# A change to a kernel

A Trainium2 kernel in raw Bass. Each change is traced through the code before it is run; then its result is given, and at the end why.

## The inputs

From the reference program:

~~~python
kernel_name = 'mk_adaln_d1_jaxref_r8_b235f4'
_drawn_inputs = setup_inputs
def setup_inputs(seed: int=0):
    np.random.seed(seed)
    _w = jnp.asarray
    def _L0_attn_setup():
        import jax, jax.numpy as jnp
        import numpy as np
        DIM = 128
        HEADS = 16
        DIM_HEAD = 64
        key = jax.random.key(seed)
        ks = jax.random.split(key, 6)
        inner = HEADS * DIM_HEAD
        s = lambda fan_in: 1.0 / np.sqrt(fan_in)
        return {'x': jax.random.normal(ks[0], (4, 512, DIM), dtype=jnp.float32), 'W_qkv': jax.random.normal(ks[1], (DIM, inner * 3), dtype=jnp.float32) * s(DIM), 'W_f': jax.random.normal(ks[2], (DIM_HEAD, DIM_HEAD), dtype=jnp.float32) * s(DIM_HEAD), 'b_f': jax.random.normal(ks[3], (DIM_HEAD,), dtype=jnp.float32) * 0.01, 'W_out': jax.random.normal(ks[4], (inner, DIM), dtype=jnp.float32) * s(inner), 'b_out': jax.random.normal(ks[5], (DIM,), dtype=jnp.float32) * 0.01}
    _L0_attn_in = _L0_attn_setup()
    def _L0_ffn_setup():
        import jax, jax.numpy as jnp
        import numpy as np
        D_MODEL = 128
        D_FFN = 256
        N_EXPERTS = 8
        TOP_K = 2
        B, S = (2, 256)
        LN_EPS = 1e-05
        key = jax.random.key(seed)
        ks = jax.random.split(key, 6)
        scale = 0.02
        x = jax.random.normal(ks[0], (B, S, D_MODEL), dtype=jnp.float32)
        w_router = jax.random.normal(ks[1], (N_EXPERTS, D_MODEL), dtype=jnp.float32) * scale
        w_gate = jax.random.normal(ks[2], (N_EXPERTS, D_FFN, D_MODEL), dtype=jnp.float32) * scale
        w_up = jax.random.normal(ks[3], (N_EXPERTS, D_FFN, D_MODEL), dtype=jnp.float32) * scale
        w_down = jax.random.normal(ks[4], (N_EXPERTS, D_MODEL, D_FFN), dtype=jnp.float32) * scale
        ln_gamma = jnp.ones((D_MODEL,), dtype=jnp.float32)
        ln_beta = jnp.zeros((D_MODEL,), dtype=jnp.float32)
        return {'x': x, 'w_router': w_router, 'w_gate': w_gate, 'w_up': w_up, 'w_down': w_down, 'ln_gamma': ln_gamma, 'ln_beta': ln_beta}
    _L0_ffn_in = _L0_ffn_setup()
    _L0_c = _w((lambda *s: np.random.randn(*s).astype(np.float32) * 0.05)(4, 128))
    _L0_wmod = _w((lambda *s: np.random.randn(*s).astype(np.float32) * 0.05)(128, 6 * 128) * 128 ** (-0.5))
    _d = {'L0_attn_x': _L0_attn_in['x'], 'L0_attn_W_qkv': _L0_attn_in['W_qkv'], 'L0_attn_W_f': _L0_attn_in['W_f'], 'L0_attn_b_f': _L0_attn_in['b_f'], 'L0_attn_W_out': _L0_attn_in['W_out'], 'L0_attn_b_out': _L0_attn_in['b_out'], 'L0_ffn_w_router': _L0_ffn_in['w_router'], 'L0_ffn_w_gate': _L0_ffn_in['w_gate'], 'L0_ffn_w_up': _L0_ffn_in['w_up'], 'L0_ffn_w_down': _L0_ffn_in['w_down'], 'L0_ffn_ln_gamma': _L0_ffn_in['ln_gamma'], 'L0_ffn_ln_beta': _L0_ffn_in['ln_beta'], 'L0_c': _L0_c, 'L0_wmod': _L0_wmod}
    _x0 = _d['L0_attn_x']
    _d['L0_attn_x'] = jax.random.normal(jax.random.fold_in(jax.random.key(seed), 1), (4, 1024, 128), dtype=_x0.dtype)
    del _x0
    return _d
def setup_inputs(seed=0):
    import zlib
    import numpy as np
    out = dict(_drawn_inputs(seed))
    spreads = {'L0_ffn_ln_gamma': (1.0, 0.2), 'L0_ffn_ln_beta': (0.0, 0.324)}
    factors = {'L0_attn_W_f': 3.586, 'L0_attn_b_f': 8.0, 'L0_attn_b_out': 4.715}
    for name, (base, spread) in spreads.items():
        noise = np.random.default_rng([zlib.crc32(name.encode()), seed]).standard_normal(out[name].shape)
        drawn = base * np.exp(spread * noise) if base else spread * noise
        out[name] = jnp.asarray(drawn.astype(out[name].dtype))
    for name, factor in factors.items():
        out[name] = (out[name] * factor).astype(out[name].dtype)
    return out
~~~

## The kernel

This version passes the check below. Parts that the changes do not touch are left out, as marked.

~~~python
from contextlib import ExitStack
import concourse.bass as bass
from concourse import mybir
ALU = mybir.AluOpType
ACT = mybir.ActivationFunctionType
F32 = mybir.dt.float32
F32R = mybir.dt.float32r
BF16 = mybir.dt.bfloat16
U32 = mybir.dt.uint32
AX_X = mybir.AxisListType.X
P = 128
def build_block(nc, x, wqkv, wf, bf, wout, bout, wrouter, wgate, wup, wdown, gamma, beta, cond, wmod, out):
    B, N, C = x.shape
    D = wf.shape[0]
    INNER = wout.shape[0]
    H = INNER // D
    E, F, _ = wgate.shape
    T = N // P
    G = T // 4
    NJ = INNER // P
    S = (2 * N + E * (P - 1)) // P
    NQ = (S + 3) // 4
    W = -(-S // 8)
    EPS = 1e-5
# ... lines 25 to 27 left out
    with ctx:
        def sb(name, shape, dt=F32):
            return ctx.enter_context(nc.sbuf_tensor(name, shape, dt))
        def sem(name):
            return ctx.enter_context(nc.semaphore(name))
        ident = sb("ident", [P, P])
# ... lines 34 to 36 left out
        sel = sb("sel", [P, NJ, P], F32R)
        head_mask = sb("head_mask", [P, NJ, H])
        iota_e = sb("iota_e", [P, T, E])
        step128 = sb("step128", [P, E, T])
        before = sb("before", [P, E, E])
# ... lines 42 to 44 left out
        wqk_hi = sb("wqk_hi", [P, 2, INNER], F32R)
        wqk_lo = sb("wqk_lo", [P, 2, INNER], F32R)
        vo = sb("vo", [P, H, P])
# ... lines 48 to 51 left out
        bf_col = sb("bf_col", [P, 1])
# ... lines 53 to 58 left out
        q_act = sb("q_act", [P, G, NJ, 4 * P])
        flat = q_act[:, :, :, :].rearrange("p g j n -> p (g j n)")
# ... lines 61 to 75 left out
        x_sb = arena_x[:, 0:INNER].rearrange("p (t c) -> p t c", c=P)
        h_sb = arena_x[:, INNER:2 * INNER].rearrange("p (t c) -> p t c", c=P)
        ht_hi = sb("ht_hi", [P, T * P], F32R)
        ht_lo = sb("ht_lo", [P, T * P], F32R)
# ... lines 80 to 88 stand in the diff
        c_b = gt_sb[:, 0:B * P].rearrange("p (b c) -> p b c", c=P)
        qn = arena_a[:, 0:INNER].rearrange("p (a n) -> p a n", a=2)
# ... lines 91 to 96 left out
        norm_of = {}
# ... lines 98 to 113 left out
        over = sb("over", [P, E, T])
        n_tiles = sb("n_tiles", [P, E])
# ... lines 116 to 122 stand in the diff
        owners_i = sb("owners_i", [P, 2, W], U32)
        octal = sb("octal", [P, W, 8])
        slot = sb("slot", [P, T, E])
        slot_p = sb("slot_p", [P, T, E])
        slots = sb("slots", [P, 2 * T])
# ... lines 128 to 135 stand in the diff
        c_nat = hid[0:B, 1, P:2 * P]
        sign_b = gate[:, :, :].rearrange("p a (b c) -> p (a b) c", c=P)
        y1 = kf[:, 0, :].rearrange("p (t c) -> p t c", c=P)
        y2 = kf[:, 1, :].rearrange("p (t c) -> p t c", c=P)
        y = gt_sb[:, :].rearrange("p (t c) -> p t c", c=P)
        x_first = flat[:, 7168:8192].rearrange("p (t c) -> p t c", c=P)
        x2_end = x_sb
        hs_end = flat[:, 4096:4096 + S * P].rearrange("p (s c) -> p s c", c=P)
        bank = [ctx.enter_context(nc.psum_tensor(f"bank{i}", [P, 512], F32)) for i in range(8)]
# ... lines 145 to 152 left out
        sel_ready, c_wide = sem("sel_ready"), sem("c_wide")
        held = sem("held")
# ... lines 155 to 162 stand in the diff
            res_ready stored""".split()
        sm = {n: sem(n) for n in names}
# ... lines 165 to 170 stand in the diff
        def quad(q):
            return range(4 * q, min(4 * q + 4, S))
        block = ctx.enter_context(nc.Block())
        @block.sync
        def _(sp):
            sp.dma_start(wqkv_nat, wqkv).then_inc(in_qkv, 16)
            x_flat, out_flat = x.rearrange("b n c -> (b n c)"), out.rearrange("b n c -> (b n c)")
            sp.dma_start(x_first[:, :, :], x_flat[0:N * C].rearrange("(t p c) -> p t c", p=P, c=C)
                         ).then_inc(sm["x_in"], 16)
            sp.wait_ge(zeroed, 1)
            sp.wait_ge(wo_zeroed, 1)
            for s in range(2):
                lo, hi = s * D, (s + 1) * D
                sp.dma_start(wf_bd[lo:hi, lo:hi], wf).then_inc(in_heads, 16)
                sp.dma_start(wo_bd[lo:hi, :, s * P:(s + 1) * P],
                             wout.rearrange("(j s e) d -> s e j d", s=2, e=D)[s]).then_inc(in_heads, 16)
                sp.dma_start(bf_col[lo:hi, :], bf.rearrange("(e a) -> e a", a=1)).then_inc(in_rows, 16)
# ... lines 188 to 193 left out
            def load_x(b):
                at = bass.ds(b * (N * C), N * C)
                sp.dma_start(x_sb[:, :, :], x_flat[at].rearrange("(t p c) -> p t c", p=P, c=C)
                             ).then_inc(sm["x_in"], 16)
# ... lines 198 to 204 left out
            def store_rows(b):
                for q in range(NQ):
                    n = len(quad(q))
                    sp.wait_ge(sm["y_copied"], b * S + 4 * q + n)
                    sp.dma_start(rows_out[4 * q * P:(4 * q + n) * P, :].rearrange("(s p) c -> p s c", p=P),
                                 y_sb[:, 4 * q:4 * q + n, :]).then_inc(sm["y_stored"], 16)
# ... lines 211 to 215 left out
            def load_again(b):
                sp.wait_ge(sm["x_used"], b + 2)
                load_x(b)
            def step(b, prev):
# ... lines 220 to 227 stand in the diff
            load_again(0)
# ... lines 229 to 242 left out
        def _(pool):
            n = [0]
            def link(ins):
                n[0] += 1
                ins.then_inc(pool_chain, 1)
                pool.wait_ge(pool_chain, n[0])
# ... lines 249 to 278 left out
            def rsqrt(k, b):
                _, _, var_e, rstd, _ = norm_of[k]
# ... lines 281 to 339 left out
        def _(act):
# ... lines 341 to 355 left out
            for b in range(B):
                act.activation(c_b[:, b, :], c_t[:, b:b + 1].to_broadcast([P, P]), ACT.Copy).then_inc(c_wide, 1)
            job[0] = 1
            act.wait_ge(su_full, 2)
            act.activation(ga_col[:, :, 0], bank[1][:, 0:B], ACT.Copy).then_inc(su_act, 1)
# ... lines 361 to 363 left out
            for k in range(2 * B):
                half = mod[:, (k // 2) * 768 + (k % 2) * 384:(k // 2) * 768 + (k % 2) * 384 + 384]
                act.wait_ge(su_full, job[0] + 1)
                act.activation(half, bank[job[0] % 8][:, 0:384], ACT.Copy).then_inc(su_act, 1)
# ... lines 368 to 370 left out
            for k in range(4):
                evac(vo[:, 4 * k:4 * k + 4, :])
# ... lines 373 to 375 left out
                evac(wd[:, k * 512:k * 512 + 512])
# ... lines 377 to 383 stand in the diff
                for t in range(T):
                    ins = act.activation(dst[:, t, :], src[:, t, :], ACT.Identity, scale=rstd[:, t:t + 1],
                                         bias=shift_k[:, t:t + 1])
                ins.then_inc(sm[f"normed{k}"], 1)
            def keys(b, routed=None, combined=None):
                for i in range(2 * T):
                    act.wait_ge(sm["k_biased"], b * 2 * T + i + 1)
                    half = kf[:, (i // 2) % 2, (i % 2) * 512:(i % 2) * 512 + 512]
                    act.activation(half, half, ACT.Relu).then_inc(sm["k_relu"], 1)
# ... lines 393 to 400 left out
            def tokens_copied(b):
                for g in range(G):
                    act.wait_ge(sm["h2t_full"], b * G + g + 1)
                    act.activation(h2t[:, g * 512:g * 512 + 512], bank[6 + g][:, :], ACT.Copy
                                   ).then_inc(sm["h2t_copied"], 1)
# ... lines 406 to 422 stand in the diff
            def queries(b, combined=None):
                act.wait_ge(sm["g_done"], b * T + T)
                if combined is not None:
                    act.wait_ge(sm["res_ready"], combined + 1)
                for k in range(2):
# ... lines 428 to 441 stand in the diff
                    act.wait_ge(sm["ft_full"], b * NQ + q + 1)
                    if q >= 2:
# ... lines 444 to 452 stand in the diff
                            fhi(i // 4 + 1)
                        act.wait_ge(sm["gu_full"], b * S + i + 1)
                        if i >= 2:
                            act.wait_ge(sm["hid_ready"], b * S + i - 1)
                        act.activation(gate[:, i % 2, :], bank[i % 2][:, 0:F], ACT.Silu).then_inc(sm["silu_done"], 1)
                    if i >= 1:
                        act.wait_ge(sm["hidt_full"], b * S + i)
                        if i >= 3:
# ... lines 461 to 468 stand in the diff
                        gap_tanh(routed)
                    if combined is not None and i in (9, 10):
                        weigh(combined, i - 9)
            def weigh(b, g, end=0):
                act.wait_ge(sm["w_ready"], b + 1)
# ... lines 474 to 477 left out
            def attended(b, scattered=None, gathered_b=None):
                if scattered is not None:
                    act.wait_ge(sm["scattered"], scattered * (32 * T) + 32 * T)
                for g in range(G):
                    act.wait_ge(sm["out_done"], b * G * NJ + NJ * (g + 1))
                    act.activation(at_sb[:, g, :], bank[4 + g][:, :], ACT.Identity, scale=ga_now[:, 0:1],
                                   bias=ga_now[:, 1:2]).then_inc(sm["at_copied"], 1)
                    if gathered_b is not None:
                        weigh(gathered_b, g)
# ... lines 487 to 494 stand in the diff
            keys(1, 0)
            queries(1)
            with act.Fori(1, B - 1) as b:
                experts(b - 1, during=b)
# ... lines 499 to 506 stand in the diff
            experts(B - 1, combined=B - 2)
# ... lines 508 to 511 left out
        def _(dve):
            n = [0]
            def link(ins):
                n[0] += 1
                ins.then_inc(dve_chain, 1)
                dve.wait_ge(dve_chain, n[0])
            def rows(ap2d, k=T):
                return ap2d.unsqueeze(1).to_broadcast([P, k, P])
            def modrow(b, k):
                return rows(mod[:, bass.ds(b * (6 * P) + k * P, P)])
            def statistics(k, src):
                stats, mv, var_e, _, _ = norm_of[k]
                for t in range(T):
                    ins = dve.bn_stats(stats[:, t, :], src[:, t, :])
                link(ins)
                for t in range(T):
                    ins = dve.bn_aggr(mv[:, t, :], stats[:, t, :])
                link(ins)
                dve.tensor_scalar(var_e[:, :], mv[:, :, 1], EPS, None, ALU.add).then_inc(sm[f"var{k}"], 1)
            def normalise(k, b, dst, src):
                _, mv, _, rstd, _ = norm_of[k]
                dve.wait_ge(sm[f"rstd{k}"], b + 1)
                for t in range(T):
                    ins = dve.tensor_scalar(dst[:, t, :], src[:, t, :], mv[:, t, 0:1], rstd[:, t:t + 1],
                                            ALU.subtract, ALU.mult)
                return ins
# ... lines 538 to 559 left out
            def rest(j, dst, hi):
                dve.wait_ge(su_act, j + 1)
                dve.tensor_tensor(dst, bank[j % 8][:, :], hi.bitcast(F32), ALU.subtract).then_inc(su_dve, 1)
            j0 = 2 + 6 + 2 * B
            for k in range(4):
                o = (k % 2) * 512
                rest(j0 + k, wqk_lo[:, k // 2, o:o + 512], wqk_hi[:, k // 2, o:o + 512])
            dve.wait_ge(su_act, j0 + 8)
            dve.wait_ge(sm["x_used"], 1)
            link(dve.tensor_tensor(x_first[:, :, :], x_first[:, :, :], modrow(0, 1), ALU.mult))
            dve.tensor_tensor(h_sb[:, :, :], x_first[:, :, :], modrow(0, 0), ALU.add).then_inc(sm["h_ready"], 1)
# ... lines 571 to 593 stand in the diff
            def picks(b):
# ... lines 595 to 608 left out
                dve.tensor_tensor(gap[:, :], top2[:, :], top1[:, :], ALU.subtract).then_inc(sm["gap_ready"], 1)
# ... lines 610 to 623 left out
                dve.tensor_copy(slots_i[:, end, :], slots[:, :]).then_inc(sm["route_ready"], 1)
# ... lines 625 to 634 left out
                dve.tensor_scalar(w1[:, end, :], th[:, :], -0.5, 0.5, ALU.mult, ALU.add).then_inc(sm["w_ready"], 1)
            def shift(k, b):
                _, mv, _, rstd, shift_k = norm_of[k]
# ... lines 638 to 651 left out
            def keys(b, routed=None, combined=None):
                bias = bf_row[:, :].unsqueeze(1).to_broadcast([P, 512 // D, D])
                for i in range(2 * T):
# ... lines 655 to 658 left out
                    if i % 2 == 0 and t >= 2:
                        dve.wait_ge(sm["g_done"], b * T + t - 1)
                        dve.wait_ge(sm["k_added"], b * (T - 1) + max(1, t - 2))
                    dst = kf[:, t % 2, (i % 2) * 512:(i % 2) * 512 + 512]
                    dve.tensor_tensor(dst.rearrange("p (h d) -> p h d", d=D),
                                      bank[Z[i % 3]][:, :].rearrange("p (h d) -> p h d", d=D), bias, ALU.add
                                      ).then_inc(sm["k_biased"], 1)
# ... lines 666 to 676 left out
                    if i % 2 and combined is not None:
                        if t == 1:
                            statistics(3, y)
                        elif t == 3:
                            shift(3, combined)
                        elif t == 6:
                            dve.wait_ge(sm["normed3"], combined + 1)
                            dve.tensor_tensor(y[:, :, :], y[:, :, :], modrow(combined, 2), ALU.mult
# ... lines 685 to 694 stand in the diff
                                       bank[6 + g][:, 0:4 * H].rearrange("p (t h) -> p t h", h=H),
                                       1e-6, None, ALU.add))
                link(dve.reciprocal(recip[:, :, 0:H], recip_in[:, :, :]))
                dve.tensor_copy(recip[:, :, 32:32 + H], recip[:, :, 0:H]).then_inc(sm["r_ready"], 1)
            def recips_rest(b, g):
                dve.wait_ge(sm["r_hi"], b * G + g + 1)
                dve.tensor_tensor(r_parts[32:64, g, :], bank[6 + g][32:64, :], r_parts[32:64, g, :].bitcast(F32),
                                  ALU.subtract).then_inc(sm["r_lo"], 1)
            def experts(b, src=x2, end=0, during=None, routed=None, combined=None):
                def flo(q):
                    w = len(quad(q)) * P
                    dve.wait_ge(sm["ft_hi"], b * NQ + q + 1)
# ... lines 707 to 714 stand in the diff
                            flo(i // 4 + 1)
                        dve.wait_ge(sm["silu_done"], b * S + i + 1)
                        if i >= 2:
                            dve.wait_ge(sm["hidt_full"], b * S + i - 1)
                        dve.tensor_tensor(hid[:, i % 2, :], bank[i % 2][:, F:2 * F], gate[:, i % 2, :], ALU.mult
                                          ).then_inc(sm["hid_ready"], 1)
                    if i >= 2:
                        dve.wait_ge(sm["y_full"], b * S + i - 1)
                        if end and i == 2:
                            dve.wait_ge(sm["y_stored"], b * (16 * NQ))
# ... lines 725 to 738 stand in the diff
                            norm2(routed, 0, x2_end)
                        elif i == 1:
                            norm2(routed, 1, x2_end)
                        elif i == 7:
                            picks(routed)
                        elif i == 10:
# ... lines 745 to 757 left out
            def weigh(b, end=0, halves=range(G)):
                dve.wait_ge(sm["w_ready"], b + 1)
# ... lines 760 to 770 left out
            def finish(b):
                dve.tensor_tensor(res[:, :, :], y[:, :, :], res[:, :, :], ALU.add).then_inc(sm["res_ready"], 1)
            def attended(b, dst=x2, combined=None, end=False):
                for g in range(G):
                    for j in range(NJ):
# ... lines 776 to 778 left out
                        dve.wait_ge(sm["rb_full"], b * G * NJ + i + 1)
                        if i >= 2:
                            dve.wait_ge(sm["out_done"], b * G * NJ + i - 1)
                        dve.tensor_tensor(qn[:, i % 2, :], bank[2 + i % 2][:, :], q_act[:, g, j, :], ALU.mult
                                          ).then_inc(sm["qn_ready"], 1)
                dve.wait_ge(sm["x_in"], 32 * B if end else b * 32 + 48)
                for g in range(G):
                    dve.wait_ge(sm["att_full"], b * G + g + 1)
                    dve.tensor_tensor(dst[:, 4 * g:4 * g + 4, :],
                                      bank[6 + g][:, :].rearrange("p (t c) -> p t c", c=P),
                                      x_sb[:, 4 * g:4 * g + 4, :], ALU.add).then_inc(sm["x2_ready"], 1)
# ... lines 790 to 798 stand in the diff
            attended(0)
            keys(1, routed=0)
            queries(1)
# ... lines 802 to 816 stand in the diff
            experts(B - 2, routed=B - 1)
            experts(B - 1, src=x2_end, end=1, combined=B - 2)
            weigh(B - 1, 1)
            statistics(3, y)
# ... lines 821 to 823 left out
        def _(pe):
# ... lines 825 to 838 left out
            pe.transpose(bk[:, 16:16 + B], c_nat[:, :], ident[0:B, 0:B]).then_inc(su_full, 1)
# ... lines 840 to 889 left out
            def product(dst, hi, lo, rhs_hi, rhs_lo):
                pe.matmul(dst, hi, rhs_hi, start=True, stop=False)
                pe.matmul(dst, hi, rhs_lo, start=False, stop=False)
                return pe.matmul(dst, lo, rhs_hi, start=False, stop=True)
            def transposes(b, ready, src, full, banks):
                pe.wait_ge(sm[ready], b + 1)
                for g in range(G):
                    for i in range(4):
                        ins = pe.transpose(bank[banks[g]][:, i * P:(i + 1) * P], src[:, 4 * g + i, :], ident[:, :])
                    ins.then_inc(sm[full], 1)
            def keys(b, routed=None):
                for t in range(T + 1):
                    if t < T:
                        for k in range(2):
# ... lines 904 to 906 left out
                            tok, o = slice(t * P, (t + 1) * P), slice(k * 512, k * 512 + 512)
# ... lines 908 to 915 left out
                    if t >= 1:
                        pe.wait_ge(sm["k_relu"], b * 2 * T + 2 * t)
# ... lines 918 to 920 left out
                        ins.then_inc(sm["g_done"], 1)
# ... lines 922 to 927 left out
            def ranks(b):
# ... lines 929 to 934 left out
                for t in range(T):
# ... lines 936 to 963 stand in the diff
                pe.transpose(bank[6 + g][0:32, 0:P], recip[:, 0, 0:32], ident[:, :])
                for i in range(4):
                    ins = pe.transpose(bank[6 + g][0:64, i * P:(i + 1) * P], recip[:, i, :], ident[:, :])
# ... lines 967 to 991 stand in the diff
                        if i % NJ == 0:
# ... lines 993 to 999 stand in the diff
                        pe.wait_ge(sm["qn_ready"], b * G * NJ + i)
                        pe.matmul(bank[4 + g][:, :], m_sb[:, j, :], qn[:, (i - 1) % 2, :], start=j == 0,
                                  stop=j == NJ - 1).then_inc(sm["out_done"], 1)
                for g in range(G):
                    pe.wait_ge(sm["at_copied"], b * G + g + 1)
                    for i in range(4):
                        ins = pe.transpose(bank[6 + g][:, i * P:(i + 1) * P], at_sb[:, g, i * P:(i + 1) * P],
# ... lines 1007 to 1013 stand in the diff
                def tokens_t(q):
# ... lines 1015 to 1017 left out
                    for i, s in enumerate(quad(q)):
                        ins = pe.transpose(bank[FT][:, i * P:(i + 1) * P], src[:, s, :], ident[:, :])
                    ins.then_inc(sm["ft_full"], 1)
                pe.wait_ge(sm["owner_ready"], b + 1)
                tokens_t(0)
# ... lines 1023 to 1031 stand in the diff
                            pe.wait_ge(sm["ft_lo"], b * NQ + i // 4 + 1)
                            tokens_t(i // 4 + 1)
                        pe.wait_ge(sm["ft_lo"], b * NQ + i // 4 + 1)
                        if i >= 2:
                            pe.wait_ge(sm["hid_ready"], b * S + i - 1)
                        tok = slice((i % 4) * P, (i % 4 + 1) * P)
# ... lines 1038 to 1043 left out
                    if 1 <= i <= S:
                        k = i - 1
                        pe.wait_ge(sm["hid_ready"], b * S + k + 1)
                        if k >= 1:
                            pe.wait_ge(sm["hidt_copied"], b * S + k)
# ... lines 1049 to 1052 left out
                    if i >= 2:
                        k = i - 2
                        pe.wait_ge(sm["hidt_copied"], b * S + k + 1)
                        if k >= 1:
                            pe.wait_ge(sm["y_copied"], b * S + k)
                        for f in range(2):
                            ins = pe.matmul(bank[YB][:, 0:P], hid_t[:, k % 2, f * P:(f + 1) * P],
# ... lines 1060 to 1071 stand in the diff
                        elif i == 6:
                            logits(routed)
                        elif i == 9:
# ... lines 1075 to 1082 stand in the diff
            pe.wait_ge(sm["ht_dve"], G)
            keys(0)
            queries(0)
            reciprocals(0)
            next_tokens(1)
            attend(0)
            pe.wait_ge(sm["ht_dve"], 2 * G)
            keys(1, 0)
            queries(1, 0)
# ... lines 1092 to 1097 stand in the diff
            attend(B - 1)
            experts(B - 2, routed=B - 1)
            experts(B - 1, src=hs_end, end=1)
# ... lines 1101 to 1119 left out
~~~

## The check

Each version is built for the chip and then run in the instruction-level simulator with its race detector on. The run must end, and the outputs must be finite and agree with the reference within bounds. A version can fail by a data race, a semaphore race, a deadlock, NaN or inf, wrong values, a read of memory that it has not written, or a refusal by the build. The simulator fills memory that was never written with NaN and refuses most reads of bytes that still belong to an earlier tile.

## Change 1, to the kernel above

~~~diff
--- before.py
+++ after.py
@@ -80,9 +80,10 @@
         kf = arena_k[:, 0:2 * INNER].rearrange("p (a n) -> p a n", a=2)
         k_sum = arena_k[:, 2 * INNER:3 * INNER]
         gt_sb = sb("gt_sb", [P, INNER])
-        ks_bd = sb("ks_bd", [P, NJ, H])
         m_sb = sb("m_sb", [P, NJ, P])
-        norm_sb = sb("norm_sb", [H, 4 * P])
+        ks_parts = sb("ks_parts", [P, NJ, 3 * H], F32R)
+        fold = sb("fold", [2 * H, H])
+        norm_sb = sb("norm_sb", [2 * H, 4 * P])
         recip_in = sb("recip_in", [P, 4, H])
         recip = sb("recip", [P, 4, 2 * 32])
         r_parts = sb("r_parts", [P, G, 4 * P], F32R)
@@ -116,7 +117,7 @@
         prior = sb("prior", [P, E, E])
         tile0 = sb("tile0", [P, E])
         tile1 = sb("tile1", [P, E])
-        passed = sb("passed", [P, S, E])
+        passed = flat[:, 7168:7168 + S * E].rearrange("p (s e) -> p s e", e=E)
         owner = sb("owner", [P, W * 8])
         coded = sb("coded", [P, W, 8])
         owners = sb("owners", [P, W])
@@ -128,8 +129,13 @@
         slots_i = sb("slots_i", [P, 2, 2 * T], U32)
         hst_hi = sb("hst_hi", [P, 2, 4 * P], F32R)
         hst_lo = sb("hst_lo", [P, 2, 4 * P], F32R)
+        def q_part(i, lo):
+            if i % 3 < 2:
+                return (hst_lo if lo else hst_hi)[:, i % 3, :]
+            return r_parts[:, lo, :]
         gate = sb("gate", [P, 2, F])
         hid = sb("hid", [P, 2, F])
+        ks_bd = gate[:, 0, 0:NJ * H].rearrange("p (j h) -> p j h", h=H)
         hid_t = sb("hid_t", [P, 2, F])
         wf_bd = hid[:, 0, 0:P]
         wr_nat = hid[0:E, 1, 0:P]
@@ -155,8 +161,8 @@
         pool_chain = sem("pool_chain")
         dve_chain = sem("dve_chain")
         act_chain = sem("act_chain")
-        names = """x_in x_used var1 rstd1 var2 rstd2 var3 rstd3 h_ready w_ready ht_full ht_act ht_dve k_full k_biased k_relu
-            g_done k_added q_full q_ready gt_copied ksum_full ks_ready m_full m_copied norm_full norm_copied normt_full
+        names = """x_in x_used var1 rstd1 var2 rstd2 var3 rstd3 h_scaled h_ready w_ready ht_full ht_act ht_dve k_full k_biased k_relu
+            g_done k_added q_full q_ready gt_copied ksum_full ks_ready m_full m_copied q_lo q_normed norm_copied normt_full
             r_ready rt_full r_hi r_lo rb_full qn_ready out_done at_copied att_full ga_ready x2_ready shift2 shift3 normed2 normed3 y_modulated h2_ready h2t_full
             h2t_copied logit_full gap_ready tanh_done picks_ready rank_full owner_ready route_ready scattered ft_full
             ft_hi ft_lo gu_full silu_done hid_ready hidt_full hidt_copied y_full y_copied y_stored y1_weighed y_taken
@@ -165,6 +171,8 @@
         hs_in = [sem(f"hs_in{q}") for q in range(NQ)]
         gathered = [sem(f"gathered{g}") for g in range(G)]
         Z = (0, 1, 4)
+        NB = (5, 3)
+        HB = (5, 6)
         MB = (6, 7, 2, 3)
         FT, HT, YB = 2, 3, 4
         SETUP_JOBS = 2 + 6 + 2 * B + 4 + 4 + E + 4
@@ -220,8 +228,8 @@
                 sp.wait_ge(sm["x2_ready"], prev * G + G)
                 load_x(b + 1)
                 load_rows(prev, hs)
+                store_rows(prev)
                 load_again(b)
-                store_rows(prev)
                 store(prev)
             sp.wait_ge(su_act, SETUP_JOBS)
             load_x(1)
@@ -377,7 +385,7 @@
             def transposed(b):
                 for g in range(G):
                     act.wait_ge(sm["ht_full"], b * G + g + 1)
-                    act.activation(ht_hi[:, g * 512:g * 512 + 512], bank[g][:, :], ACT.Copy).then_inc(sm["ht_act"], 1)
+                    act.activation(ht_hi[:, g * 512:g * 512 + 512], bank[HB[g]][:, :], ACT.Copy).then_inc(sm["ht_act"], 1)
             def normalise(k, b, dst, src):
                 _, _, _, rstd, shift_k = norm_of[k]
                 act.wait_ge(sm[f"shift{k}"], b + 1)
@@ -406,17 +414,18 @@
             def gap_tanh(b):
                 act.wait_ge(sm["gap_ready"], b + 1)
                 act.activation(th[:, :], gap[:, :], ACT.Tanh, scale=0.5).then_inc(sm["tanh_done"], 1)
-            def q_relu(b, g):
-                for j in range(NJ):
-                    i = NJ * g + j
-                    act.wait_ge(sm["q_full"], b * G * NJ + i + 1)
-                    act.activation(q_act[:, g, j, :], bank[Z[i % 3]][:, :], ACT.Relu, bias=bf_col[:, 0:1]
-                                   ).then_inc(sm["q_ready"], 1)
+            def q_relu(b, i):
+                z = bank[Z[i % 3]][:, :]
+                act.wait_ge(sm["q_full"], b * G * NJ + i + 1)
+                act.activation(q_act[:, i // NJ, i % NJ, :], z, ACT.Relu, bias=bf_col[:, 0:1])
+                if i >= 3:
+                    act.wait_ge(sm["q_normed"], b * G * NJ + i - 2)
+                act.activation(q_part(i, 0), z, ACT.Relu, bias=bf_col[:, 0:1]).then_inc(sm["q_ready"], 1)
             def norms(b, g):
-                act.wait_ge(sm["norm_full"], b * G + g + 1)
+                act.wait_ge(sm["q_normed"], b * G * NJ + NJ * (g + 1))
                 if g:
                     act.wait_ge(sm["normt_full"], b * G + g)
-                act.activation(norm_sb[:, :], bank[5 - g][0:H, :], ACT.Copy).then_inc(sm["norm_copied"], 1)
+                act.activation(norm_sb[:, :], bank[NB[g]][0:2 * H, :], ACT.Copy).then_inc(sm["norm_copied"], 1)
             def recips(b, g):
                 act.wait_ge(sm["rt_full"], b * G + g + 1)
                 act.activation(r_parts[0:64, g, :], bank[6 + g][0:64, :], ACT.Copy).then_inc(sm["r_hi"], 1)
@@ -428,14 +437,19 @@
                     act.activation(gt_sb[:, k * 512:k * 512 + 512], bank[2 + k][:, :], ACT.Copy
                                    ).then_inc(sm["gt_copied"], 1)
                 q_relu(b, 0)
+                q_relu(b, 1)
                 for k in range(4):
                     act.wait_ge(sm["m_full"], b * 4 + k + 1)
                     mb = bank[MB[k]][:, :].rearrange("p (a s d) -> p a s d", a=2, s=2)
                     act.activation(m_sb[0:D, 2 * k:2 * k + 2, :], mb[0:D, :, 0, :], ACT.Copy)
                     act.activation(m_sb[D:P, 2 * k:2 * k + 2, :], mb[D:P, :, 1, :], ACT.Copy
                                    ).then_inc(sm["m_copied"], 1)
-                q_relu(b, 1)
-                norms(b, 0)
+                for i in range(2, G * NJ):
+                    q_relu(b, i)
+                    if i == 11:
+                        norms(b, 0)
+                recips(b, 0)
+                norms(b, 1)
             def experts(b, during=None, routed=None, combined=None):
                 def fhi(q):
                     w = len(quad(q)) * P
@@ -444,9 +458,6 @@
                         act.wait_ge(sm["gu_full"], b * S + 4 * q - 4)
                     act.activation(hst_hi[:, q % 2, 0:w], bank[FT][:, 0:w], ACT.Copy).then_inc(sm["ft_hi"], 1)
                 fhi(0)
-                if during is not None:
-                    norms(during, 1)
-                    transposed(during + 1)
                 for i in range(S + 1):
                     if i < S:
                         if i % 4 == 0 and i // 4 + 1 < NQ:
@@ -461,8 +472,10 @@
                             act.wait_ge(sm["y_full"], b * S + i - 2)
                         act.activation(hid_t[:, (i - 1) % 2, :], bank[HT][:, 0:F], ACT.Copy
                                        ).then_inc(sm["hidt_copied"], 1)
-                    if during is not None and i in (2, 5):
-                        recips(during, i // 5)
+                    if during is not None and i == 3:
+                        recips(during, 1)
+                    if during is not None and i == 20:
+                        transposed(during + 1)
                     if routed is not None and i == 5:
                         tokens_copied(routed)
                     if routed is not None and i == 9:
@@ -487,8 +500,6 @@
             transposed(0)
             keys(0)
             queries(0)
-            norms(0, 1)
-            recips(0, 0)
             recips(0, 1)
             transposed(1)
             attended(0)
@@ -499,8 +510,6 @@
                 attended(b, b - 1, b - 1)
                 keys(b + 1, b, b - 1)
                 queries(b + 1, b - 1)
-            norms(B - 1, 1)
-            recips(B - 1, 0)
             recips(B - 1, 1)
             attended(B - 1, scattered=B - 2)
             experts(B - 2, routed=B - 1)
@@ -571,23 +580,45 @@
             for e in range(E):
                 rest(j0 + 8 + e, wgu_lo[:, e * 512:e * 512 + 512], wgu_hi[:, e * 512:e * 512 + 512])
             dve.memset(picks_bf[:, :, :], 0.0)
+            dve.memset(ks_parts[:, :, :].bitcast(F32), 0.0)
+            link(dve.tensor_tensor(fold[:, :], ident[0:2 * H, 0:H], ident[0:2 * H, H:2 * H], ALU.add))
             dve.memset(owner[:, S:], 0.0)
             for k in range(8):
                 dve.memset(octal[:, :, k:k + 1], float(E ** k))
-            dve.memset(r_parts[:, :, :].bitcast(F32), 0.0)
             link(dve.memset(recip[:, :, :], 0.0))
-            def norm1(b):
-                dve.wait_ge(sm["x_in"], b * 32)
-                statistics(1, x_sb)
-                normalise(1, b, h_sb, x_sb).then_inc(sm["x_used"], 1)
-                dve.wait_ge(sm["x_used"], b + 1)
-                link(dve.tensor_tensor(h_sb[:, :, :], h_sb[:, :, :], modrow(b, 1), ALU.mult))
-                dve.tensor_tensor(h_sb[:, :, :], h_sb[:, :, :], modrow(b, 0), ALU.add).then_inc(sm["h_ready"], 1)
+            def norm1(b, part):
+                stats, mv, var_e, rstd, _ = norm_of[1]
+                if part == 0:
+                    dve.wait_ge(sm["x_in"], b * 32)
+                if part < 2:
+                    for t in range(4 * part, 4 * part + 4):
+                        ins = dve.bn_stats(stats[:, t, :], x_sb[:, t, :])
+                    if part == 1:
+                        link(ins)
+                elif part == 2:
+                    for t in range(T):
+                        ins = dve.bn_aggr(mv[:, t, :], stats[:, t, :])
+                    link(ins)
+                    dve.tensor_scalar(var_e[:, :], mv[:, :, 1], EPS, None, ALU.add).then_inc(sm["var1"], 1)
+                elif part < 7:
+                    if part == 3:
+                        dve.wait_ge(sm["rstd1"], b + 1)
+                    for t in range(2 * (part - 3), 2 * (part - 3) + 2):
+                        ins = dve.tensor_scalar(h_sb[:, t, :], x_sb[:, t, :], mv[:, t, 0:1], rstd[:, t:t + 1],
+                                                ALU.subtract, ALU.mult)
+                    if part == 6:
+                        ins.then_inc(sm["x_used"], 1)
+                elif part == 7:
+                    dve.wait_ge(sm["x_used"], b + 1)
+                    dve.tensor_tensor(h_sb[:, :, :], h_sb[:, :, :], modrow(b, 1), ALU.mult).then_inc(sm["h_scaled"], 1)
+                else:
+                    dve.wait_ge(sm["h_scaled"], b)
+                    dve.tensor_tensor(h_sb[:, :, :], h_sb[:, :, :], modrow(b, 0), ALU.add).then_inc(sm["h_ready"], 1)
             def h_rest(b):
                 for g in range(G):
                     dve.wait_ge(sm["ht_act"], b * G + g + 1)
                     o = g * 512
-                    dve.tensor_tensor(ht_lo[:, o:o + 512], bank[g][:, :], ht_hi[:, o:o + 512].bitcast(F32),
+                    dve.tensor_tensor(ht_lo[:, o:o + 512], bank[HB[g]][:, :], ht_hi[:, o:o + 512].bitcast(F32),
                                       ALU.subtract).then_inc(sm["ht_dve"], 1)
             def wide(ap, k=E):
                 return ap.unsqueeze(2).to_broadcast([P, ap.shape[1], k])
@@ -685,10 +716,20 @@
                                               ).then_inc(sm["y_modulated"], 1)
             def queries(b):
                 link(dve.tensor_copy(ga_now[:, :], ga_col[:, :, :].rearrange("p b k -> p (b k)")[:, bass.ds(b * 2, 2)]))
-                dve.wait_ge(sm["ksum_full"], b + 1)
-                dve.tensor_tensor(ks_bd[:, :, :], head_mask[:, :, :],
-                                  bank[5][:, 0:NJ].unsqueeze(2).to_broadcast([P, NJ, H]), ALU.mult
-                                  ).then_inc(sm["ks_ready"], 1)
+                for i in range(G * NJ):
+                    if i == 2:
+                        dve.wait_ge(sm["ksum_full"], b + 1)
+                        link(dve.tensor_tensor(ks_bd[:, :, :], head_mask[:, :, :],
+                                               bank[5][:, 0:NJ].unsqueeze(2).to_broadcast([P, NJ, H]), ALU.mult))
+                        link(dve.tensor_copy(ks_parts[:, :, H:2 * H], ks_bd[:, :, :]))
+                        dve.tensor_tensor(ks_parts[:, :, 0:H], ks_bd[:, :, :], ks_parts[:, :, H:2 * H].bitcast(F32),
+                                          ALU.subtract).then_inc(sm["ks_ready"], 1)
+                    dve.wait_ge(sm["q_ready"], b * G * NJ + i + 1)
+                    dve.tensor_tensor(q_part(i, 1), q_act[:, i // NJ, i % NJ, :], q_part(i, 0).bitcast(F32),
+                                      ALU.subtract).then_inc(sm["q_lo"], 1)
+                    if i == 14:
+                        recips(b, 0)
+                recips_rest(b, 0)
             def recips(b, g):
                 dve.wait_ge(sm["normt_full"], b * G + g + 1)
                 link(dve.tensor_scalar(recip_in[:, :, :],
@@ -707,8 +748,6 @@
                     dve.tensor_tensor(hst_lo[:, q % 2, 0:w], bank[FT][:, 0:w],
                                       hst_hi[:, q % 2, 0:w].bitcast(F32), ALU.subtract).then_inc(sm["ft_lo"], 1)
                 flo(0)
-                if during is not None:
-                    h_rest(during + 1)
                 for i in range(S + 2):
                     if i < S:
                         if i % 4 == 0 and i // 4 + 1 < NQ:
@@ -725,14 +764,14 @@
                         dve.tensor_copy(y_sb[:, i - 2, :], bank[YB][:, 0:P]).then_inc(sm["y_copied"], 1)
                     if during is not None:
                         if i == 0:
-                            recips(during, 0)
-                        elif i == 2:
-                            recips_rest(during, 0)
+                            recips(during, 1)
                         elif i == 3:
-                            recips(during, 1)
-                        elif i == 5:
                             recips_rest(during, 1)
-                    if i == (20 if end else 8):
+                        if 6 <= i < 15:
+                            norm1(during + 1, i - 6)
+                        elif i == 21:
+                            h_rest(during + 1)
+                    if i == (20 if end else 17):
                         onto_x2(b, src)
                     if routed is not None:
                         if i == 0:
@@ -790,9 +829,8 @@
             h_rest(0)
             keys(0)
             queries(0)
-            norm1(1)
-            recips(0, 0)
-            recips_rest(0, 0)
+            for part in range(9):
+                norm1(1, part)
             recips(0, 1)
             recips_rest(0, 1)
             h_rest(1)
@@ -802,15 +840,12 @@
             with dve.Fori(1, B - 1) as b:
                 dve.sem_clear(dve_chain)
                 n[0] = 0
-                norm1(b + 1)
                 experts(b - 1, during=b)
                 attended(b, combined=b - 1)
                 keys(b + 1, routed=b, combined=b - 1)
                 queries(b + 1)
             dve.sem_clear(dve_chain)
             n[0] = 0
-            recips(B - 1, 0)
-            recips_rest(B - 1, 0)
             recips(B - 1, 1)
             recips_rest(B - 1, 1)
             attended(B - 1, dst=x2_end, end=True)
@@ -936,28 +971,25 @@
                     ins = pe.matmul(bank[6][:, 0:E], ones_bf[:, :], picks_bf[:, T - 1 + t, :], start=t == 0,
                                     stop=t == T - 1)
                 ins.then_inc(sm["rank_full"], 1)
-            def q_features(b, g):
-                for j in range(NJ):
-                    i = NJ * g + j
-                    if i >= 3:
-                        pe.wait_ge(sm["q_ready"], b * G * NJ + i - 2)
-                    f, tok = slice(j * P, (j + 1) * P), slice(g * 512, g * 512 + 512)
-                    product(bank[Z[i % 3]][:, :], wqk_hi[:, 0, f], wqk_lo[:, 0, f], ht_hi[:, tok], ht_lo[:, tok]
-                            ).then_inc(sm["q_full"], 1)
-            def norms(b, g):
-                if g:
-                    pe.wait_ge(sm["q_ready"], b * G * NJ + 2 * NJ)
-                for j in range(NJ):
-                    if g == 0:
-                        pe.wait_ge(sm["q_ready"], b * G * NJ + j + 1)
-                    ins = pe.matmul(bank[5 - g][0:H, :], ks_bd[:, j, :], q_act[:, g, j, :], start=j == 0,
-                                    stop=j == NJ - 1)
-                ins.then_inc(sm["norm_full"], 1)
+            def q_features(b, i):
+                if i >= 3:
+                    pe.wait_ge(sm["q_ready"], b * G * NJ + i - 2)
+                g, j = divmod(i, NJ)
+                f, tok = slice(j * P, (j + 1) * P), slice(g * 512, g * 512 + 512)
+                product(bank[Z[i % 3]][:, :], wqk_hi[:, 0, f], wqk_lo[:, 0, f], ht_hi[:, tok], ht_lo[:, tok]
+                        ).then_inc(sm["q_full"], 1)
+            def normaliser(b, i):
+                g, j = divmod(i, NJ)
+                dst = bank[NB[g]][0:2 * H, :]
+                pe.wait_ge(sm["q_lo"], b * G * NJ + i + 1)
+                pe.matmul(dst, ks_parts[:, j, 0:2 * H], q_part(i, 0), start=j == 0, stop=False)
+                pe.matmul(dst, ks_parts[:, j, H:3 * H], q_part(i, 1), start=False, stop=j == NJ - 1
+                          ).then_inc(sm["q_normed"], 1)
             def norms_t(b, g):
                 pe.wait_ge(sm["norm_copied"], b * G + g + 1)
                 for i in range(4):
-                    ins = pe.matmul(bank[6 + g][:, H * i:H * i + H], norm_sb[:, i * P:(i + 1) * P],
-                                    ident[0:H, 0:H], start=True, stop=True)
+                    ins = pe.matmul(bank[6 + g][:, H * i:H * i + H], norm_sb[:, i * P:(i + 1) * P], fold[:, :],
+                                    start=True, stop=True)
                 ins.then_inc(sm["normt_full"], 1)
             def recips_t(b, g):
                 pe.wait_ge(sm["r_ready"], b * G + g + 1)
@@ -967,25 +999,34 @@
                 ins.then_inc(sm["rt_full"], 1)
             def queries(b, routed=None):
                 q_features(b, 0)
-                if routed is not None:
-                    pe.wait_ge(sm["route_ready"], routed + 1)
+                q_features(b, 1)
+                pe.wait_ge(sm["gt_copied"], b * 2 + 2)
+                for k in range(4):
+                    if k == 0 and routed is not None:
+                        pe.wait_ge(sm["route_ready"], routed + 1)
+                    for i in range(2):
+                        j = 2 * k + i
+                        ins = pe.matmul(bank[MB[k]][:, i * 256:(i + 1) * 256], gt_sb[:, j * P:(j + 1) * P],
+                                        vo[:, 2 * j:2 * j + 2, :], start=True, stop=True)
+                    ins.then_inc(sm["m_full"], 1)
                 pe.wait_ge(sm["k_added"], b * (T - 1) + T - 1)
                 for j in range(NJ):
                     ins = pe.matmul(bank[5][:, j:j + 1], k_sum[:, j * P:(j + 1) * P], ones_col[:, :],
                                     start=True, stop=True)
                 ins.then_inc(sm["ksum_full"], 1)
-                pe.wait_ge(sm["gt_copied"], b * 2 + 2)
-                for k in range(4):
-                    for i in range(2):
-                        j = 2 * k + i
-                        ins = pe.matmul(bank[MB[k]][:, i * 256:(i + 1) * 256], gt_sb[:, j * P:(j + 1) * P],
-                                        vo[:, 2 * j:2 * j + 2, :], start=True, stop=True)
-                    ins.then_inc(sm["m_full"], 1)
-                q_features(b, 1)
-                pe.wait_ge(sm["ks_ready"], b + 1)
-                pe.wait_ge(sm["m_copied"], b * 4 + 4)
-                norms(b, 0)
-                norms(b, 1)
+                for i in range(2, G * NJ + 3):
+                    if i < G * NJ:
+                        q_features(b, i)
+                    if i == 3:
+                        pe.wait_ge(sm["ks_ready"], b + 1)
+                    if i == 11:
+                        pe.wait_ge(sm["m_copied"], b * 4 + 4)
+                    if i >= 3:
+                        normaliser(b, i - 3)
+                    if i == 13:
+                        norms_t(b, 0)
+                    if i == G * NJ + 1:
+                        recips_t(b, 0)
             def attend(b):
                 for i in range(G * NJ + 1):
                     if i < G * NJ:
@@ -993,7 +1034,7 @@
                             pe.wait_ge(sm["r_lo"], b * G + i // NJ + 1)
                         if i >= 2:
                             pe.wait_ge(sm["qn_ready"], b * G * NJ + i - 1)
-                        pe.matmul(bank[2 + i % 2][:, :], sel[:, i % NJ, :], r_parts[:, i // NJ, :], start=True,
+                        pe.matmul(bank[2 + i % 2][:, :], sel[0:64, i % NJ, :], r_parts[0:64, i // NJ, :], start=True,
                                   stop=True).then_inc(sm["rb_full"], 1)
                     if i >= 1:
                         g, j = divmod(i - 1, NJ)
@@ -1007,7 +1048,7 @@
                                            ident[:, :])
                     ins.then_inc(sm["att_full"], 1)
             def next_tokens(b):
-                transposes(b, "h_ready", h_sb, "ht_full", (0, 1))
+                transposes(b, "h_ready", h_sb, "ht_full", HB)
             def experts(b, src=hs, end=0, during=None, routed=None):
                 def experts_of(w):
                     return pe.value_load(owners_i[0:1, end, w:w + 1], min_val=0, max_val=E ** 8 - 1)
@@ -1023,9 +1064,7 @@
                 word = experts_of(0)
                 expert = {}
                 if during is not None:
-                    norms_t(during, 0)
-                    next_tokens(during + 1)
-                    pe.wait_ge(sm["ht_dve"], during * G + 2 * G)
+                    norms_t(during, 1)
                 for i in range(S + 2):
                     if i < S:
                         if i % 4 == 0 and i // 4 + 1 < NQ:
@@ -1060,12 +1099,10 @@
                                             wd[:, bass.ds(expert[k] * (2 * P) + f * P, P)], start=f == 0, stop=f == 1)
                         ins.then_inc(sm["y_full"], 1)
                     if during is not None:
-                        if i == 2:
-                            recips_t(during, 0)
-                        elif i == 3:
-                            norms_t(during, 1)
-                        elif i == 5:
+                        if i == 3:
                             recips_t(during, 1)
+                        elif i == 20:
+                            next_tokens(during + 1)
                     if routed is not None:
                         if i == 4:
                             transposes(routed, "h2_ready", h2, "h2t_full", (6, 7))
@@ -1075,8 +1112,6 @@
                             ranks(routed)
                 pe.wait_ge(sm["y_copied"], b * S + S)
             def reciprocals(b):
-                norms_t(b, 0)
-                recips_t(b, 0)
                 norms_t(b, 1)
                 recips_t(b, 1)
             next_tokens(0)
@@ -1092,6 +1127,7 @@
             with pe.Fori(1, B - 1) as b:
                 experts(b - 1, during=b)
                 attend(b)
+                pe.wait_ge(sm["ht_dve"], b * G + 2 * G)
                 keys(b + 1, b)
                 queries(b + 1, b)
             reciprocals(B - 1)
~~~

### Trace

1. Hunks, in order, with B=4, T=8, G=2, NJ=8, H=16, S=23, NQ=6:
- Buffers: `ks_parts` [128,8,48] F32R and `fold` [32,16] are added, and `norm_sb` grows to 32 rows.
- `passed` becomes a view of `flat` from column 7168.
- `q_part` reuses `hst_hi`, `hst_lo` and `r_parts`. `ks_bd` becomes a view of `gate[:, 0]`.
- Semaphores: `h_scaled`, `q_lo` and `q_normed` are added, `norm_full` is removed. `NB=(5,3)` and `HB=(5,6)` name banks.
- SP: `store_rows(prev)` moves before `load_again(b)`.
- ACT: `transposed` reads `HB`; `q_relu` goes per i with two outputs; norms and recips move.
- DVE: setup memsets change; `norm1` is split into 9 parts; `h_rest` uses `HB`; `queries` makes the low parts; `onto_x2` moves from i=8 to i=17.
- PE: `normaliser` replaces the fp32 norm matmuls; the m products come before ksum; `attend` uses K=64; the `ht_dve` wait follows `attend`.

2. Arithmetic of the normaliser. The columns of `ks_parts` are [lo, hi, 0]. The first matmul takes 0:32 against q_hi, giving rows lo·q_hi and hi·q_hi. The second takes 16:48 against q_lo, adding hi·q_lo to rows 0:16 and zero to rows 16:32. `fold[k,h]` is 1 for k=h and k=16+h, so `norms_t` sums both row groups. Operands are F32R on both sides; `norm_sb` and `fold` are both F32, each with 32 partitions. The result is right. The zero third is written by the `ks_parts` memset, ahead of `ks_ready` in DVE order with linked instructions between.

3. Does the group in bank 5 open while ksum is still being read? ksum lies in `bank[5][:, 0:NJ]`. DVE reads it before `ks_ready`, and PE has `pe.wait_ge(sm["ks_ready"], b + 1)` at i=3, before normaliser(0). Group 1 uses bank 3, also `MB[3]`; the `m_copied` wait at i=11 precedes normaliser(8). `norms_t(b,0)` into bank 6 at i=13 sits behind the same wait. The groups lie in different banks, so neither start clears the other's has_written bits.

4. Slots of `q_part`. i=0,3,... use hst slot 0, i=1,4,... slot 1, i=2,5,...,14 use r_parts. At i=3 ACT waits q_normed 1, which is normaliser(0), the last reader of slot 0. DVE's low write waits q_ready 4, later still. At i=15 the wait is 13, for normaliser(12). The first use, i=0..2, waits only on q_full, but PE issues that after all its expert and attend matmuls, which complete in program order. No overwrite is found.

5. Is `r_parts[:,0]` overwritten by recips while normaliser(14) reads it? `recips_t(b,0)` runs at i=17 after normaliser(14), and ACT's `recips` waits on its rt_full. After that only DVE's `recips_rest` and attend read it in this block. `recips(b,1)` comes later still, so `r_parts[:,1]` is free too. Rows 64:128 may now hold q data, but attend reads `sel[0:64]` and `r_parts[0:64]` only. The removed memset is therefore not missed: ACT writes rows 0:64 from the transposed `recip`, whose padding is zero.

6. Can queries deadlock? PE at i=3 needs ks_ready and q_lo 1; DVE has done i=0,1 and makes the keys at its i=2 after ksum_full, which PE issued before its loop. ACT q_relu(3) needs q_normed 1. At i=11 ACT needs q_normed 9: PE's i=11 gives q_full 12, then normaliser(8). ACT `norms(b,0)` follows and PE's i=13 waits on it after q_features(13), which needs only q_ready 11. DVE i=14 needs q_ready 15, available from PE i=14, then recips with normt_full from i=13. PE i=17 needs r_ready. ACT q_relu(15) needs q_normed 13, given at i=15. normaliser(15) at i=18 needs q_lo 16, which follows DVE recips. All waits are met.

7. `norm1` in the experts loop: parts 0..8 fall at i=6..14. x_in for b+1 comes from `load_x(b + 1)`, before `load_rows`. h_scaled is incremented once per block from block 1, and block b waits for b. x_used reaches b+1 after part 6. The Pool program is unchanged, and its order of `rsqrt(1, ...)` against the scatter is left out, so that cannot be traced. PE's `next_tokens` at i=20 needs h_ready from i=14. ACT `transposed` at i=20 needs ht_full. DVE reaches `h_rest` at i=21 after silu 22, which ACT gives after `transposed`; its y_full 20 comes from PE i=21, needing hid_ready 21 from DVE i=20. No cycle.

8. Does the moved ht_dve wait expose bank 5 in attend? Attend writes bank 5 from its second group, after qn_ready. DVE issues those increments in `attended`, after `h_rest`, on a strict FIFO queue, and `h_rest` had waited for ht_act. Both readers precede. Bank 6 comes later again. `keys` follows the explicit wait.

9. SP order. `store_rows(b-1)` needs all 23 y copies. Does any of them need `load_again(b)`? `attended(b)` waits for x_in b*32+48, but it comes after the experts in DVE order. The swap only delays a load.

10. `passed` covers flat 7168..7352. The query write there is i=14 (g=1, j=6), whose q_full is issued after the route_ready wait at k=0. `hs_end` ends at 4096+2944=7040. `x_first` is consumed before h_ready. The exact writer lines are left out. `ks_bd` in `gate`: the last silu value is read by DVE earlier, with linked instructions between, and the next silu follows gu_full, behind ks_ready.

11. `next_tokens(0)` now writes banks 5 and 6 instead of 0 and 1. In setup, jobs 29 and 30 use those banks and DVE reads them in `rest(j0 + 8 + e, ...)`, issued after the first h_ready. So h_ready alone does not order these reads against PE. A closing wait of PE on su_dve would have to stand in the omitted setup lines; the printed ones neither show nor exclude it. This is the weakest place. `keys(0)` waits on ht_dve, too late for it.

12. The net space is +1536+64-736-512=352 bytes; the total cannot be formed. `onto_x2` at i=17 still precedes `attended(b)`; its body is left out.

13. Weighing: every traced ring, bank and count closes. The riskiest new access traced in full is q_part in `r_parts`, closed by `act.wait_ge(sm["q_normed"], b * G * NJ + i - 2)` and the place of recips_t. The remaining doubt is a PSUM race in banks 5 and 6 at the end of setup, then the Pool order. The forecast is a pass, with moderate confidence.

Verdict before the run: it passes the check (chance of passing: 60 in 100).

### Result

The version passed the check.

## Why change 1 passed

A near version failed with a data race:

~~~text
RaceCondition: Single-core race (core 0)
WRITE(q_act) without proper synchronization with prior op READ(q_act) which is DVE instruction #224, but this WRITE is only synchronized with DVE instructions through #221.
Prior Instruction I-2242 : DVE TensorReduce wait:S[dve_chain]>=50 out=[dt.float32@owner_set:[[24, 128], [1, 23]]] in=[dt.float32@q_act_set+1024:[[8192, 128], [8, 23], [1, 8]]] op=AluOpType.add axis=AxisListType.X  update:S[dve_chain]++1
Current Instruction I-966 : ACT Activation wait:S[q_full]>=19 out=[dt.float32@q_act_set+1024:[[8192, 128], [1, 512]]] in=[dt.float32@bank4_set:[[512, 128], [1, 512]], dt.float32@bf_col_set:[[1, 128], [1, 1]], 1, 0] func=ActivationFunctionType.Relu 
~~~

From that version to this one:

~~~diff
--- before.py
+++ after.py
@@ -118,5 +118,5 @@
         tile0 = sb("tile0", [P, E])
         tile1 = sb("tile1", [P, E])
-        passed = flat[:, T * P:T * P + S * E].rearrange("p (s e) -> p s e", e=E)
+        passed = flat[:, 7168:7168 + S * E].rearrange("p (s e) -> p s e", e=E)
         owner = sb("owner", [P, W * 8])
         coded = sb("coded", [P, W, 8])
~~~

The easiest place to break was `passed`, no longer its own buffer but a view of `flat`, the memory of `q_act`. DVE reads it in the owner reduction. ACT later overwrites the same bytes in `q_relu`, so that write must be ordered behind the read.

Column 7168 is 14·512, the tile of i=14. Before ACT reaches that write, `q_relu(b, 13)` has passed `act.wait_ge(sm["q_normed"], b * G * NJ + i - 2)`, count 11 of the block. That count comes from `normaliser(b, 10)`, which waited for `q_lo` 11. DVE raises `q_lo` in `queries`, after the routing work of `keys`, and the reduction's `dve_chain` increment shows that `link` made DVE wait for it.

The near version put `passed` at `T * P` = 1024, the tile of i=2. Its message matches: ACT waits `S[q_full]>=19`, which is 16+3 (b=1, i=2), and writes `q_act_set+1024` while DVE #224 reads from there. The `q_normed` wait starts only at i=3. ACT was ordered with DVE only through #221, likely by way of PE's `route_ready` wait. The deciding rule, from code and message, is that a wait covers only what its increment follows.

On a chip. No chip run of this version is shown, and a pass in the simulator leaves that open.

The trace in hindsight. The forecast was right, but step 10 closed the deciding place on an insufficient wait. It rests on "whose q_full is issued after the route_ready wait"; that is true of i=2 as well, and the near version raced there. The `q_lo` to `q_normed` chain does protect i=14. Steps 4 and 6 recount those waits correctly without applying them to `passed`. Recounted, no number is false. Steps 10 and 11 leaned on left-out lines. The result settles, for the simulator, the doubts about banks 5 and 6 at the end of setup and about the Pool order.

To carry over. When a scratch buffer is moved into memory that another engine later overwrites, find the last reader and check that the wait before the first overlapping write counts an increment made after that read; the offset chosen can decide whether such a wait exists.
